# A change to a kernel

A Trainium2 kernel in raw Bass. Each change is traced through the code before it is run; then its result is given, and at the end why.

## The inputs

From the reference program:

~~~python
kernel_name = 'mk_adaln_ffn_d1_seqx_r8_59e4d1'
~~~

The reference program's inputs, by name, type and shape:

~~~text
x: float32 [16, 128, 256]
cond_2048: float32 [16, 256]
L0_cond_ada_w: float32 [256, 1536]
L0_cond_ada_b: float32 [1536]
L0_cond_qkv_w: float32 [256, 6144]
L0_cond_qkv_b: float32 [6144]
L0_cond_out_w: float32 [2048, 256]
L0_cond_out_b: float32 [256]
L0_cond_ffn_w1: float32 [256, 1024]
L0_cond_ffn_b1: float32 [1024]
L0_cond_ffn_w2: float32 [1024, 256]
L0_cond_ffn_b2: float32 [256]
L0_ffn_attn_norm_w: float32 [256]
L0_ffn_q_w: float32 [2048, 256]
L0_ffn_k_w: float32 [512, 256]
L0_ffn_v_w: float32 [512, 256]
L0_ffn_o_w: float32 [256, 2048]
L0_ffn_q_norm_w: float32 [128]
L0_ffn_k_norm_w: float32 [128]
L0_ffn_ffn_norm_w: float32 [256]
L0_ffn_gate_w: float32 [8, 256]
L0_ffn_wg: float32 [8, 176, 256]
L0_ffn_wu: float32 [8, 176, 256]
L0_ffn_wd: float32 [8, 256, 176]
~~~

## The kernel

This version passes the check below. Parts that the changes do not touch are left out, as marked.

~~~python
import concourse.bass as bass
from concourse import mybir
from contextlib import ExitStack
F32 = mybir.dt.float32
F32R = mybir.dt.float32r
BF16 = mybir.dt.bfloat16
I32 = mybir.dt.int32
U32 = mybir.dt.uint32
ALU = mybir.AluOpType
ACT = mybir.ActivationFunctionType
X = mybir.AxisListType.X
B, T, D = 16, 128, 256
P = 128
KD = D // P
GB = 4
NG = B // GB
GT = GB * T
H, DH = 16, 128
# ... lines 19 to 22 left out
E, I = 8, 176
IC = I // 2
CH = 8
BA = 12
K0 = 2 * (BA - GB) - (E - 1)
K1 = 2 * BA - (E - 1) - K0
NT = 2 * B + E - 1
K2 = NT - K0 - K1
T1, T2 = K0, K0 + K1
A_DONE = 2 * BA + E - 1
# ... lines 33 to 35 left out
SCALE = DH ** -0.5
EPS = 1e-6
KB = 1024
def program(nc, ins, out):
    ctx = ExitStack()
    with ctx:
# ... lines 42 to 53 left out
        def sem(name):
            return ctx.enter_context(nc.semaphore(name))
        xres = sb("xres", [P, B, D])
        act_t = sb("act_t", [P, KD, B * T])
        cur_hi = sb("cur_hi", [P, KD, GT], F32R)
        cur_lo = sb("cur_lo", [P, KD, GT], F32R)
# ... lines 60 to 63 left out
        ada_t = sb("ada_t", [P, 4, KD, B])
        ada_bt = sb("ada_bt", [P, 12])
        bqkv = sb("bqkv", [P, 3, H])
        b1 = sb("b1", [P, NF])
        norm_w = sb("norm_w", [P, 2, KD])
        bn = sb("bn", [P, GB, 6])
# ... lines 70 to 80 left out
        WORK = W + 128 * KB
# ... lines 82 to 98 left out
        cond_t = sb("cond_t", [P, KD, B], at=WORK + 30 * KB)
# ... lines 100 to 152 left out
        early = place["act_t"][0]
# ... lines 154 to 157 left out
        h_t = sb("h_t", [P, KD, GT], at=early)
# ... lines 159 to 163 left out
        etile = sb("etile", [P, NT], at=W + 25 * KB + 256)
        goal = sb("goal", [P, 12], U32, at=W + 25 * KB + 512)
        e16 = sb("e16", [P, E], at=W + 25 * KB + 576)
        first = sb("first", [P, 3 * E], at=W + 25 * KB + 608)
# ... lines 168 to 178 left out
        before = sb("before", [P, E, E], at=W + 27 * KB + 256)
# ... lines 180 to 190 left out
        weight = sb("weight", [P, 2, B], at=W + 31 * KB + 768)
        tile_f = sb("tile_f", [P, K2], at=W + 31 * KB + 896)
        tile_e = sb("tile_e", [P, NT], I32, at=W + 27 * KB + 768)
        e_base = sb("e_base", [P, E], at=W + 30 * KB + 896)
        acc = sb("acc", [P, E], at=W + 30 * KB + 928)
        base_i = sb("base_i", [P, NT], I32, at=W + 26 * KB)
# ... lines 197 to 199 left out
        match = sb("match", [P, 2, BA, E], at=place["gt"][0])
# ... lines 201 to 208 left out
        xt_hi = sb("xt_hi", [P, 2, KD * P], F32R, at=place["cur_hi"][0])
        xt_lo = sb("xt_lo", [P, 2, KD * P], F32R, at=place["cur_hi"][0] + 2 * KB)
        ht = sb("ht", [IC, 2, 2 * P], at=place["cur_lo"][0])
# ... lines 212 to 214 left out
        got_t = sb("got_t", [P, B, 2, D], at=W + 80 * KB)
        x0 = sb("x0", [P, B, D], at=W2 + 16 * KB)
        bank = [ctx.enter_context(nc.psum_tensor(f"bank{i}", [P, 512], F32)) for i in range(8)]
        xs_dram = nc.dram_tensor("token_scratch", (ROWS, DW), F32).ap()
        y_dram = nc.dram_tensor("expert_scratch", (B * 2 * T, D), F32).ap()
# ... lines 220 to 225 stand in the diff
        PAIR = 48
        RING0 = (PAIR - 16, PAIR, PAIR, PAIR)
        d_scratch = sem("d_scratch")
        d_gate = sem("d_gate")
        d_wq, d_wkv, d_oproj, d_rope = sem("d_wq"), sem("d_wkv"), sem("d_oproj"), sem("d_rope")
        d_w3 = [sem(f"d_w3{k}") for k in range(KD)]
        d_wd, d_router = sem("d_wd"), sem("d_router")
        d_send = [sem(f"d_send{c}") for c in range(3)]
        SENT = 16 * 2 * GB
# ... lines 235 to 241 stand in the diff
        w_lo1p = sem("w_lo1p")
        def lo1(c, i):
            return (w_lo1p, 3 * c + i + 1) if c < 2 else (w_lo1, 3 * (c - 2) + i + 1)
        w_hi2, w_lo2 = sem("w_hi2"), sem("w_lo2")
        n_bn, n_st, n_ve, n_rs, n_xn, n_tp, n_ev = (
# ... lines 247 to 252 stand in the diff
            sem(f"a_{x}") for x in ("q", "k", "v", "mx", "ex", "ri", "pn", "pt", "oh", "ol"))
        r_gb, r_b, r_mul, r_x = sem("r_gb"), sem("r_b"), sem("r_mul"), sem("r_x")
        f_up, f_dp, f_g, f_h, f_l = (sem(f"f_{x}") for x in ("up", "dp", "g", "h", "l"))
        w_ohi3, w_olo3 = sem("w_ohi3"), sem("w_olo3")
        w_hi3, w_lo3, g_tab = sem("w_hi3"), sem("w_lo3"), sem("g_tab")
        g_kp, g_vp, g_qp, g_tp, g_qtp, g_op, g_pvp, g_ktp, g_sp = (
            sem(f"g_{x}") for x in ("kp", "vp", "qp", "tp", "qtp", "op", "pvp", "ktp", "sp"))
        g_ex, g_ksq, g_sq, g_ph, g_vh, g_qt, g_oh, g_kt = (
            sem(f"g_{x}") for x in ("ex", "ksq", "sq", "ph", "vh", "qt", "oh", "kt"))
        g_x, g_mx, g_nb, g_kb, g_qb, g_ks, g_kr, g_ss, g_ri, g_ol = (
            sem(f"g_{x}") for x in ("x", "mx", "nb", "kb", "qb", "ks", "kr", "ss", "ri", "ol"))
        g_ka, g_rk, g_kv, g_qr, g_rq, g_qv, g_pn = (
            sem(f"g_{x}") for x in ("ka", "rk", "kv", "qr", "rq", "qv", "pn"))
        w_hi4, w_lo4 = sem("w_hi4"), sem("w_lo4")
        e_xp, e_xh, e_xl, e_gu, e_sg, e_h, e_hp, e_hh, e_dp, e_o = (
            sem(f"e_{x}") for x in ("xp", "xh", "xl", "gu", "sg", "h", "hp", "hh", "dp", "o"))
        t_lg, t_ex, t_v0, t_v, t_cb = (
            sem(f"t_{x}") for x in ("lg", "ex", "v0", "v", "cb"))
# ... lines 271 to 276 stand in the diff
        S_PLACE = [s + GS for s in S_PLACE0]
        S_LIST = (S_PLACE[1] + L0, S_PLACE[2] + L1, S_PLACE[3] + L2)
        S_WEIGHT, S_WEIGHT1 = S_LIST[2] + 3, S_LIST[2] + 6
        sent = [(d_send[0], SENT), (d_send[0], 2 * SENT), (d_send[1], SENT), (d_send[2], SENT)]
# ... lines 281 to 304 left out
        def attention2(step, expert=None):
            for u in range(4 * GB):
                step(Step(0, u, True))
            for g in range(1, NG):
                for u in range(4 * GB):
                    step(Step(g, u, False))
            for u in DRAIN:
# ... lines 312 to 317 stand in the diff
        def pair_part(c, i):
            hs, cs = slice(2 * c, 2 * c + 2), slice(2 * DH * c, 2 * DH * (c + 1))
            if i == 0:
                return [w[:, hs].rearrange("p h c k d -> p (h c k d)") for w in (wqk_lo, wqk_raw, wqk_hi)]
# ... lines 322 to 329 left out
        def _(sp):
            def load_x(g):
                sp.dma_start(xres[:, g * GB:(g + 1) * GB, :],
                             ins["x"][g * GB:(g + 1) * GB].rearrange("b t d -> t b d")).then_inc(d_x[g], 16)
            def load_pair(c):
                hs, cs = slice(2 * c, 2 * c + 2), slice(2 * DH * c, 2 * DH * (c + 1))
# ... lines 336 to 346 stand in the diff
            load_x(1)
            for c in range(2, H // 2):
                load_pair(c)
            sp.dma_start(b1[:], ins["b1"]).then_inc(d_small, 16)
            sp.dma_start(norm_w[:], ins["norm_w"]).then_inc(d_small, 16)
            sp.dma_start(obias[:], ins["out_b"].partition_broadcast(P)).then_inc(d_small, 16)
            for g in range(2, NG):
                load_x(g)
# ... lines 355 to 357 left out
            sp.wait_ge(n_tp, 2 * NG)
            sp.dma_start(gate[:], gates_dram[0:GB, 0, :].partition_broadcast(P)).then_inc(d_gate, 16)
            for g in range(1, NG):
                sp.wait_ge(n_tp, 2 * (NG + g))
                sp.dma_start(gate[:], gates_dram[bass.ds(g * GB, GB), 0, :].partition_broadcast(P)).then_inc(d_gate, 16)
            sp.wait_ge(a_kp, 3 * H + 8)
            sp.dma_start(w1_raw[:], ins["w1"]).then_inc(d_w1, 16)
            sp.dma_start(w2_raw[:], ins["w2"]).then_inc(d_w2, 16)
            sp.wait_ge(a_vp, NG * H)
            sp.dma_start(wkv_raw[:], ins["wkv"]).then_inc(d_wkv, 16)
            sp.dma_start(wq_raw[:], ins["wq"]).then_inc(d_wq, 16)
            sp.wait_ge(a_op, NG * H)
            sp.dma_start(wo2_raw[:], ins["wo2"]).then_inc(d_oproj, 16)
            sp.dma_start(rope[:], ins["qk_norm"].partition_broadcast(P)).then_inc(d_rope, 16)
            sp.dma_start(cos_sin[:], ins["cos_sin"]).then_inc(d_rope, 16)
            sp.wait_ge(r_b, BIASED)
            sp.dma_start(obias[:], ins["b2"].partition_broadcast(P)).then_inc(d_small, 16)
            sp.wait_ge(n_tp, 2 * (2 * NG))
            sp.dma_start(gate[:], gates_dram[0:GB, 1, :].partition_broadcast(P)).then_inc(d_gate, 16)
            for g in range(1, NG):
                sp.wait_ge(n_tp, 2 * (2 * NG + g))
                sp.dma_start(gate[:], gates_dram[bass.ds(g * GB, GB), 1, :].partition_broadcast(P)).then_inc(d_gate, 16)
            sp.wait_ge(f_up, NG * NF)
            sp.wait_ge(f_dp, NG * NF)
            sp.dma_start(w3_raw[0][:], ins["w3"][0]).then_inc(d_w3[0], 16)
            sp.dma_start(rw[:], ins["rw"]).then_inc(d_router, 16)
            sp.dma_start(w_row[:], ins["w_row"].partition_broadcast(P)).then_inc(d_router, 16)
# ... lines 385 to 387 left out
            sp.wait_ge(c_lo, KD * 3 * NG)
            sp.dma_start(w3_raw[1][:], ins["w3"][1]).then_inc(d_w3[1], 16)
            def load_tile(i):
                if i == 0:
                    sp.wait_ge(g_vp, B)
                    sp.wait_ge(s_v, S_LIST[0])
                    sp.wait_ge(*sent[1])
                if i == T1:
                    sp.wait_ge(s_v, S_LIST[1])
                    sp.wait_ge(*sent[2])
                if i == T2:
                    sp.wait_ge(s_v, S_LIST[2])
# ... lines 400 to 404 left out
                sp.dma_start(xs[:, i % NX], xs_dram[bass.ds(at, P)]).then_inc(d_ring[i % NX], 16)
            def load_result(b):
                if b == 0:
                    sp.wait_ge(g_op, NG * 4 * GB)
                if b in (0, BA):
                    last = (A_DONE if b == 0 else NT) - 1
                    for s in range(NO):
                        sp.wait_ge(d_eo[s], 16 * ((last - s) // NO + 1))
# ... lines 413 to 419 stand in the diff
                    sp.wait_ge(g_sp, NG * 4 * GB)
                    sp.wait_ge(g_pvp, NG * 4 * GB)
                sp.dma_start(x0[:, g * GB:(g + 1) * GB],
                             ins["x"][g * GB:(g + 1) * GB].rearrange("b t d -> t b d")).then_inc(d_x[g], 16)
# ... lines 424 to 427 left out
            sp.dma_start(wd[:], ins["wd"]).then_inc(d_wd, 16)
            for i in range(NX - 1, NT):
                load_tile(i)
                if i in (12, 15, 18, 21):
# ... lines 432 to 442 stand in the diff
        def _(pool):
            nc.gpsimd.memset(neg_half[:], -0.5).then_inc(consts, 1)
            nc.gpsimd.memset(ident[:], 0.0).then_inc(consts, 1)
# ... lines 446 to 449 left out
            def norm(n, rms=False):
                pool.wait_ge(n_st, n + 1)
                nc.gpsimd.tensor_tensor(vare[:], mv[:, :, 1], eps[:, 0:GB], ALU.add).then_inc(n_ve, 1)
                if rms:
                    nc.gpsimd.tensor_tensor(mean2[:], mv[:, :, 0], mv[:, :, 0], ALU.mult).then_inc(n_m2, 1)
# ... lines 455 to 461 left out
            for c, i in ((c, i) for c in range(2) for i in range(3)):
                lo, raw, hi = pair_part(c, i)
                if c == 0 and i == 1:
                    pool.wait_ge(c_lo, KD)
                pool.wait_ge(w_hi1, 3 * c + i + 1)
                nc.gpsimd.tensor_tensor(lo, raw, hi.bitcast(F32), ALU.subtract).then_inc(w_lo1p, 1)
            def sequence_bias(g, b):
                pool.wait_ge(d_small, 16 * 3)
                pool.wait_ge(d_gate, 16 * (g + 1))
                if b > 0:
                    pool.wait_ge(r_b, GB * g + b)
                nc.gpsimd.tensor_tensor(gb1[:], gate[:, b], obias[:], ALU.mult).then_inc(r_gb, 1)
                xs = xres[:, bass.ds(g * GB + b, 1), :].rearrange("p a d -> p (a d)")
                pool.wait_ge(r_gb, GB * g + b + 1)
                nc.gpsimd.tensor_tensor(xs, xs, gb1[:], ALU.add).then_inc(r_b, 1)
            def gated_bias(g):
                pool.wait_ge(d_small, 16 * 4)
                pool.wait_ge(d_gate, 16 * (NG + g + 1))
                if g > 0:
                    pool.wait_ge(r_b, BIASED + g)
                nc.gpsimd.tensor_tensor(gb2[:], gate[:], obias[:].unsqueeze(1).broadcast_to([P, GB, D]),
                                        ALU.mult).then_inc(r_gb, 1)
            def add_bias(g):
                pool.wait_ge(r_gb, BIASED + g + 1)
                xg = xres[:, g * GB:(g + 1) * GB]
                nc.gpsimd.tensor_tensor(xg, xg, gb2[:], ALU.add).then_inc(r_b, 1)
            def normalise(n, h):
                pool.wait_ge(a_ri, n + 1)
                nc.gpsimd.tensor_tensor(p1[:, h % 2], p1[:, h % 2],
                                        rinv[:, h % 2].unsqueeze(2).broadcast_to([P, GB, T]),
                                        ALU.mult).then_inc(a_pn, 1)
            def attention1(g, first):
                for h in range(H):
# ... lines 495 to 504 left out
                    if g == NG - 1 and h == 12:
                        pool.wait_ge(w_hi2, 1)
                        nc.gpsimd.tensor_tensor(w1_lo[:, 0:NF // 2], w1_raw[:, 0:NF // 2],
                                                w1_hi[:, 0:NF // 2].bitcast(F32), ALU.subtract).then_inc(w_lo2, 1)
# ... lines 509 to 522 left out
            def send(r, j):
                b, k = j // 2, j % 2
                if j == 0:
                    if r == 0:
                        pool.wait_ge(d_scratch, 32)
                    pool.wait_ge(s_v, S_PLACE[r])
# ... lines 529 to 546 left out
            def step(s):
# ... lines 548 to 563 left out
                if s.live(3):
                    pool.wait_ge(g_ri, n - 2)
                    nc.gpsimd.tensor_tensor(p2[:, (s.u - 3) % 2], p2[:, (s.u - 3) % 2],
                                            rinv[:, (s.u - 3) % 2].unsqueeze(2).broadcast_to([P, REP, T]),
                                            ALU.mult).then_inc(g_pn, 1)
# ... lines 569 to 587 left out
                if s.g == NG - 1 and W31_STEP <= s.u < W31_STEP + 4:
                    for t in (2 * (s.u - W31_STEP), 2 * (s.u - W31_STEP) + 1):
                        pool.wait_ge(w_hi4, E + t + 1)
                        nc.gpsimd.tensor_tensor(w3_lo[1][:, t], w3_raw[1][:, t], w3_hi[1][:, t].bitcast(F32),
                                                ALU.subtract).then_inc(w_lo4p, 1)
# ... lines 593 to 611 left out
            def add_input(g):
                pool.wait_ge(d_x[g], 32)
                if g == 0:
                    pool.wait_ge(g_x, B)
                if g == NG - 1:
# ... lines 617 to 622 stand in the diff
            attention2(step, expert)
            for i in range(FIRST, NT + 3):
                if i == 9 - TILES:
                    for j in range(2 * GB):
                        send(NG - 1, j)
# ... lines 628 to 633 stand in the diff
                act.wait_ge(t_v0, 2 * r + 2)
                nc.scalar.activation(probs[:], probs[:], ACT.Exp).then_inc(t_ex, 1)
            def cur_ahead(g, k):
                act.wait_ge(n_ev, 2 * (NG + g + 2))
                nc.scalar.activation(ffn_in[(g + 1) % 2][0][:, k], act_t[:, k, bass.ds((g + 1) % NG * GT, GT)],
                                     ACT.Copy).then_inc(c_hi, 1)
            def cur(c, g):
                for k in range(KD):
                    nc.scalar.activation(cur_hi[:, k], act_t[:, k, bass.ds(g * GT, GT)], ACT.Copy).then_inc(c_hi, 1)
            def split_pair(c):
# ... lines 644 to 646 left out
                else:
                    act.wait_ge(d_ring[c], PAIR)
                if c == 4:
                    act.wait_ge(ada_p, 2)
                    act.wait_ge(ada_s, 9)
# ... lines 652 to 672 stand in the diff
                if not isinstance(n, int) or n >= 2:
                    act.wait_ge(a_tp, n - 1)
                for b in range(GB):
                    last = nc.scalar.activation(p1[:, h % 2, b], bank[3][:, b * T:(b + 1) * T], ACT.Exp,
                                                bias=nmax[:, h % 2, b:b + 1], accum_out=rsum[:, h % 2, b:b + 1])
                last.then_inc(a_ex, 1)
            def o_hi(n, h):
# ... lines 680 to 682 left out
                nc.scalar.activation(o1_hi[:, h % 2], bank[5][:], ACT.Identity,
                                     bias=bqkv[:, 2, h:h + 1]).then_inc(a_oh, 1)
            def attention1(g, first):
                for h in range(H):
                    n = g * H + h
                    if h == 0 and not first:
                        act.wait_ge(n_ev, 2 * (g + 1))
# ... lines 690 to 696 left out
                    nc.scalar.activation(q1[:, h % 2], bank[0][:], ACT.Identity, scale=SCALE,
                                         bias=bqkv[:, 0, h:h + 1]).then_inc(a_q, 1)
# ... lines 699 to 705 left out
                    nc.scalar.activation(v1[:, h // 2 % 2, h % 2 * 2:h % 2 * 2 + 2],
                                         bank[2][:].rearrange("p (b d) -> p b d", b=2), ACT.Copy).then_inc(a_v, 1)
# ... lines 708 to 711 left out
            def split2(weights, half):
# ... lines 713 to 716 left out
                nc.scalar.activation(hi[:, fs], raw[:, fs], ACT.Copy).then_inc(w_hi2, 1)
# ... lines 718 to 722 left out
            def split3(c):
                act.wait_ge(d_wkv, 16)
                nc.scalar.activation(wkv_hi[:, :, bass.ds(c * 256, 256)], wkv_raw[:, :, bass.ds(c * 256, 256)],
                                     ACT.Copy).then_inc(w_hi3, 1)
                act.wait_ge(d_wq, 16)
                nc.scalar.activation(wq_hi[:, :, bass.ds(c * 512, 512)], wq_raw[:, :, bass.ds(c * 512, 512)],
                                     ACT.Copy).then_inc(w_hi3, 1)
            def split_out(c):
                act.wait_ge(d_oproj, 16)
                nc.scalar.activation(wo2_hi[:, bass.ds(c * 4, 4)], wo2_raw[:, bass.ds(c * 4, 4)],
                                     ACT.Copy).then_inc(w_ohi3, 1)
            n = NG * H
            act.wait_ge(n_ev, 2 * (NG + 1))
# ... lines 736 to 741 left out
            def h_round(m, f, first):
# ... lines 743 to 745 left out
                nc.scalar.activation(h_hi[:, f % 2], hf[:, f % 2], ACT.Copy).then_inc(f_h, 1)
# ... lines 747 to 773 left out
            def step(s):
                n, new_seq = s.n, s.new() and s.kv == 0
                if s.u == 0:
                    if not s.first:
                        act.wait_ge(n_ev, 2 * (2 * NG + s.g + 1))
# ... lines 779 to 783 left out
                if s.live(3):
# ... lines 785 to 787 left out
                    for j in range(REP):
                        last = nc.scalar.activation(p2[:, (s.u - 3) % 2, j], bank[3][:, j * T:(j + 1) * T], ACT.Exp,
                                                    scale=rq[:, (s.u - 3) % 4, j:j + 1],
# ... lines 791 to 793 left out
                if new_seq:
# ... lines 795 to 797 left out
                    nc.scalar.activation(ksq[:], bank[1][:], ACT.Square, scale=SCALE).then_inc(g_ksq, 1)
                if s.new():
# ... lines 800 to 802 left out
                    nc.scalar.activation(sq[:], bank[0][:], ACT.Square, scale=SCALE).then_inc(g_sq, 1)
                if s.u == 12 and not s.first:
                    router_exp(s.g - 1)
                if s.live(5):
# ... lines 807 to 809 left out
                    nc.scalar.activation(o2_hi[:], bank[6][:], ACT.Copy).then_inc(g_oh, 1)
                if s.live(1):
# ... lines 812 to 814 left out
                    nc.scalar.activation(q_t[:, (s.u - 1) % 2], bank[4][:], ACT.Copy).then_inc(g_qt, 1)
                if s.live(4):
# ... lines 817 to 819 left out
                    nc.scalar.activation(pt2[:], bank[5][:], ACT.Copy).then_inc(g_ph, 1)
                if new_seq:
# ... lines 822 to 826 left out
                    nc.scalar.activation(v2[:, s.b % 2], bank[2][:], ACT.Copy).then_inc(g_vh, 1)
                if s.new() and s.kv == 1:
# ... lines 829 to 831 left out
                    nc.scalar.activation(k_t[:, s.b % 2], bank[1][:], ACT.Copy).then_inc(g_kt, 1)
                if s.first and s.u == 3:
                    split_out(NG - 1)
                if s.first and W3_STEP <= s.u < W3_STEP + E:
                    act.wait_ge(d_w3[0], 16)
                    nc.scalar.activation(w3_hi[0][:, s.u - W3_STEP], w3_raw[0][:, s.u - W3_STEP], ACT.Copy).then_inc(w_hi4, 1)
                if s.g == NG - 1 and W31_STEP <= s.u < W31_STEP + 4:
                    act.wait_ge(d_w3[1], 16)
                    for t in (2 * (s.u - W31_STEP), 2 * (s.u - W31_STEP) + 1):
                        nc.scalar.activation(w3_hi[1][:, t], w3_raw[1][:, t], ACT.Copy).then_inc(w_hi4, 1)
# ... lines 842 to 845 left out
            def x_hi(i):
# ... lines 847 to 849 left out
                nc.scalar.activation(xt_hi[:, i % 2], bank[0][:, 0:D], ACT.Copy).then_inc(e_xh, 1)
# ... lines 851 to 855 left out
            def h_out(i):
# ... lines 857 to 859 left out
                nc.scalar.activation(ht[:, i % 2], bank[3][0:IC, 0:D], ACT.Copy).then_inc(e_hh, 1)
            def expert_out(i):
                act.wait_ge(e_dp, i + 1)
                if i == 0:
                    act.wait_ge(g_qr, NG * 4 * GB)
                    act.wait_ge(g_ss, NG * 4 * GB)
# ... lines 866 to 871 stand in the diff
            def expert(i):
                if i == 7 - TILES:
                    row_half(4 * NG - 1, 1, bank[7])
                if i < NT:
# ... lines 876 to 878 left out
                if 0 <= i - 1 < NT:
# ... lines 880 to 882 left out
                if 0 <= i - 2 < NT:
                    h_out(i - 2)
                if 0 <= i - 3 < NT:
                    expert_out(i - 3)
# ... lines 887 to 892 stand in the diff
                for b in range(GB):
                    last = nc.vector.bn_stats(bn[:, b], xres[:, bass.ds(g * GB + b, 1), :].rearrange("p a d -> p (a d)"))
                last.then_inc(n_bn, 1)
            def norm_sums():
                for b in range(GB):
                    last = nc.vector.bn_aggr(mv[:, b], bn[:, b])
                last.then_inc(n_st, 1)
            def norm_apply(n, g):
                dve.wait_ge(n_rs, n + 1)
                for b in range(GB):
                    last = nc.vector.tensor_scalar(xn[:, b], xres[:, bass.ds(g * GB + b, 1), :].rearrange("p a d -> p (a d)"),
                                                   mv[:, b, 0:1], rstd[:, b:b + 1], ALU.subtract, ALU.mult)
                last.then_inc(n_xn, 1)
            def norm_apply_rms(n, g):
                dve.wait_ge(n_rs, n + 1)
                for b in range(GB):
                    last = nc.vector.tensor_scalar(xn[:, b], xres[:, bass.ds(g * GB + b, 1), :].rearrange("p a d -> p (a d)"),
                                                   rstd[:, b:b + 1], None, ALU.mult)
                last.then_inc(n_xn, 1)
            def norm_rows(n, g):
                dve.wait_ge(n_rs, n + 1)
                dve.wait_ge(d_router, 32)
                for b in range(GB):
                    last = nc.vector.scalar_tensor_tensor(
                        out=rows[:, b, 0:D], in0=xres[:, bass.ds(g * GB + b, 1), :].rearrange("p a d -> p (a d)"),
                        scalar=rstd[:, b:b + 1], in1=w_row[:], op0=ALU.mult, op1=ALU.mult)
                last.then_inc(n_xn, 1)
            def rows_turned(n, g, k, src):
                dve.wait_ge(n_tp, 2 * n + k + 1)
                nc.vector.tensor_copy(h_t[:, k], src[:]).then_inc(n_ev, 1)
            def norm_weight(n, g, k, kind, src):
                dve.wait_ge(n_tp, 2 * n + k + 1)
                nc.vector.tensor_scalar(span(act_t, k, g), src[:], norm_w[:, kind, k:k + 1], None,
                                        ALU.mult).then_inc(n_ev, 1)
            def norm_ada(n, g, k, kind, src):
                dve.wait_ge(n_tp, 2 * n + k + 1)
                for b in range(GB):
                    last = nc.vector.tensor_scalar(span(act_t, k, g, b, 1), src[:, b * T:(b + 1) * T],
                                                   ada_t[:, 2 * kind + 1, k, bass.ds(g * GB + b, 1)],
                                                   ada_t[:, 2 * kind, k, bass.ds(g * GB + b, 1)], ALU.mult, ALU.add)
                last.then_inc(n_ev, 1)
            def routing_part(r, part, src=None):
                p = probs[:]
                wide = [P, GB, E]
                if part == 0:
# ... lines 938 to 941 left out
                    nc.vector.tensor_tensor(p, lg, r4[:, 0].unsqueeze(2).broadcast_to(wide), ALU.subtract).then_inc(t_v0, 1)
# ... lines 943 to 949 left out
                if part == 1:
# ... lines 951 to 955 left out
                    inc(nc.vector.tensor_tensor(p, p, r4[:, 2].unsqueeze(2).broadcast_to(wide), ALU.mult))
# ... lines 957 to 977 left out
                if part == 4:
# ... lines 979 to 988 left out
                    nc.vector.tensor_tensor(comb[:, bass.ds(r * GB, GB), :], p, r4[:, 1].unsqueeze(2).broadcast_to(wide),
                                            ALU.mult).then_inc(t_cb, 1)
            def place_rows(r, part):
                sl, tw = slot[:, r * GB:(r + 1) * GB], two[:, :, r * GB:(r + 1) * GB]
                done = [S_PLACE0[r] + part]
                def after():
                    dve.wait_ge(s_v, done[0])
                def inc(i):
                    done[0] += 1
                    i.then_inc(s_v, 1)
# ... lines 999 to 1021 left out
            def list_steps(p):
# ... lines 1023 to 1026 left out
                def after():
                    dve.wait_ge(s_v, done[0])
                def inc(i):
                    done[0] += 1
                    i.then_inc(s_v, 1)
# ... lines 1032 to 1083 left out
                def addresses():
                    after()
                    inc(nc.vector.tensor_tensor(
                        ah[:], ps[:], end[:, 0:m - 1].unsqueeze(1).broadcast_to([P, k, m - 1]), ALU.mult))
# ... lines 1088 to 1093 left out
                    inc(nc.vector.tensor_scalar(base_i[:, at:at + k], tile_f[:, 0:k], float(P), None, ALU.mult))
                def consumed():
                    if p < 2:
                        inc(nc.vector.tensor_scalar(full[:], skip[:, 0:E], -1.0, float(k), ALU.mult, ALU.add))
# ... lines 1098 to 1104 left out
            def weights(b0, n, after, inc):
# ... lines 1106 to 1110 left out
                inc(nc.vector.tensor_tensor(
                    mt, mt, comb[:, b0:b0 + n].unsqueeze(1).broadcast_to([P, 2, n, E]), ALU.mult))
                after()
                inc(nc.vector.tensor_reduce(weight[:, :, b0:b0 + n], mt, X, ALU.add))
            def seq_weights(b0, n, s0):
                done = [s0]
                def after():
                    dve.wait_ge(s_v, done[0])
                def inc(i):
                    done[0] += 1
                    i.then_inc(s_v, 1)
                after()
                weights(b0, n, after, inc)
            def cur_rest_ahead(g, k):
                hi, lo = ffn_in[(g + 1) % 2]
                dve.wait_ge(c_hi, KD * (NG + g + 1) + k + 1)
                nc.vector.tensor_tensor(lo[:, k], act_t[:, k, bass.ds((g + 1) % NG * GT, GT)], hi[:, k].bitcast(F32),
                                        ALU.subtract).then_inc(c_lo, 1)
            def cur_rest(c, g):
                for k in range(KD):
                    dve.wait_ge(c_hi, KD * c + k + 1)
                    nc.vector.tensor_tensor(cur_lo[:, k], act_t[:, k, bass.ds(g * GT, GT)], cur_hi[:, k].bitcast(F32),
                                            ALU.subtract).then_inc(c_lo, 1)
            def residual_scale(r, j):
# ... lines 1135 to 1138 left out
                nc.vector.tensor_tensor(gate[:, 2 * j:2 * j + 2], bank[6 + j][:].rearrange("p (b d) -> p b d", b=2),
                                        gate[:, 2 * j:2 * j + 2], ALU.mult).then_inc(r_mul, 1)
            def residual_add(r, g):
                if r >= NG:
                    dve.wait_ge(r_b, BIASED + r - NG + 1)
                for j in range(2):
                    xs = xres[:, bass.ds(g * GB + 2 * j, 2), :]
                    dve.wait_ge(r_mul, 2 * r + j + 1)
                    nc.vector.tensor_tensor(xs, xs, gate[:, 2 * j:2 * j + 2], ALU.add).then_inc(r_x, 1)
            def ada_vectors(chunks):
                for i, c in chunks:
                    for k in range(KD):
                        nc.vector.tensor_scalar(ada_t[:, i, k], bank[7][:, (i * KD + k) * B:(i * KD + k + 1) * B],
                                                ada_bt[:, c * KD + k:c * KD + k + 1], float(i % 2),
                                                ALU.add, ALU.add).then_inc(ada_s, 1)
            def split_part(c, i):
                lo, raw, hi = pair_part(c, i)
# ... lines 1156 to 1170 stand in the diff
                                        negate=True).then_inc(a_mx, 1)
            def p_t(n):
                dve.wait_ge(a_tp, n + 1)
                if not isinstance(n, int) or n >= 1:
# ... lines 1175 to 1179 left out
            def o_lo(n, h):
                dve.wait_ge(a_oh, n + 1)
                nc.vector.scalar_tensor_tensor(out=o1_lo[:, h % 2], in0=bank[5][:], scalar=bqkv[:, 2, h:h + 1],
                                               in1=o1_hi[:, h % 2].bitcast(F32), op0=ALU.add,
                                               op1=ALU.subtract).then_inc(a_ol, 1)
            def attention1(g, first):
                for h in range(H):
# ... lines 1187 to 1193 stand in the diff
                    if job and job.part == 0:
                        if first:
                            dve.wait_ge(d_x[job.g], 16)
                        else:
# ... lines 1198 to 1210 left out
                    if job and job.part == 0:
                        norm_stats(job.g)
                        dve.wait_ge(n_bn, job.n + 1)
# ... lines 1214 to 1219 left out
                    nc.vector.tensor_scalar(k1[:, h % 2], bank[1][:], bqkv[:, 1, h:h + 1], None, ALU.add).then_inc(a_k, 1)
# ... lines 1221 to 1235 left out
            def split2(weights, half):
# ... lines 1237 to 1240 left out
                nc.vector.tensor_tensor(lo[:, fs], raw[:, fs], hi[:, fs].bitcast(F32), ALU.subtract).then_inc(w_lo2, 1)
# ... lines 1242 to 1244 left out
            def split3(c):
                for i, (lo, hi, raw, w) in enumerate(((wkv_lo, wkv_hi, wkv_raw, 256), (wq_lo, wq_hi, wq_raw, 512))):
                    cols = bass.ds(c * w, w)
                    dve.wait_ge(w_hi3, 2 * c + i + 1)
                    nc.vector.tensor_tensor(lo[:, :, cols], raw[:, :, cols], hi[:, :, cols].bitcast(F32),
                                            ALU.subtract).then_inc(w_lo3, 1)
            def split_out(c):
                tiles = bass.ds(c * 4, 4)
                dve.wait_ge(w_ohi3, c + 1)
                nc.vector.tensor_tensor(wo2_lo[:, tiles], wo2_raw[:, tiles], wo2_hi[:, tiles].bitcast(F32),
                                        ALU.subtract).then_inc(w_olo3, 1)
# ... lines 1256 to 1262 left out
            def h_rest(m, f, first):
# ... lines 1264 to 1268 left out
                nc.vector.tensor_tensor(h_lo[:, f % 2], hf[:, f % 2], h_hi[:, f % 2].bitcast(F32),
                                        ALU.subtract).then_inc(f_l, 1)
            def ffn1(g, first):
                done = NG - 1 if first else g - 1
                for f in range(NF):
                    m = g * NF + f
                    if f == 4:
                        dve.wait_ge(n_bn, 2 * NG + g)
# ... lines 1277 to 1304 left out
                    if f == 6:
                        split3(g)
                        if first:
                            dve.wait_ge(d_rope, 32)
                            for i in range(4):
                                nc.vector.scalar_tensor_tensor(out=rope[:, i], in0=rope[:, i], scalar=SCALE if i < 2 else 1.0,
                                                               in1=cos_sin[:, i % 2], op0=ALU.mult,
                                                               op1=ALU.mult).then_inc(g_tab, 1)
# ... lines 1313 to 1326 left out
            def rotate(out_cos, out_sin, src, table, cos_free, sin_free, done):
# ... lines 1328 to 1334 left out
                nc.vector.tensor_tensor(out_sin.rearrange("p (h c d) -> p h c d", c=2, d=DH // 2),
                                        src.rearrange("p (h c d) -> p h c d", c=2, d=DH // 2)[:, :, ::-1, :],
                                        rope[:, table + 1].rearrange("p (c d) -> p c d", c=2).unsqueeze(1)
                                        .broadcast_to([P, 4, 2, DH // 2]), ALU.mult).then_inc(done, 1)
            list0, list1, list2 = list_steps(0), list_steps(1), list_steps(2)
            def step(s):
# ... lines 1341 to 1350 left out
                if s.first and s.u == 14:
# ... lines 1352 to 1355 left out
                    nc.vector.tensor_scalar(e_base[:], iota[:, 0:E], float(CAP), None, ALU.mult).then_inc(g_tab, 1)
# ... lines 1357 to 1367 left out
                if s.live(3):
# ... lines 1369 to 1373 left out
                    nc.vector.tensor_tensor(nb[:, (s.u - 3) % 2], nmax[:, (s.u - 3) % 2], rq[:, (s.u - 3) % 4],
                                            ALU.mult).then_inc(g_nb, 1)
# ... lines 1376 to 1382 left out
                if s.u == 7:
                    dve.wait_ge(n_bn, prev + 1)
                if s.first and s.u == 1:
                    rotate_queries()
                if s.new() and s.kv == 1:
# ... lines 1388 to 1390 left out
                    nc.vector.tensor_tensor(kh, kh, rk[:].unsqueeze(2).broadcast_to([P, HKV, DH]),
                                            ALU.mult).then_inc(g_kr, 1)
# ... lines 1393 to 1415 left out
                if s.live(5):
                    dve.wait_ge(g_oh, n - 4)
                    nc.vector.tensor_tensor(o2_lo[:], bank[6][:], o2_hi[:].bitcast(F32), ALU.subtract).then_inc(g_ol, 1)
# ... lines 1419 to 1449 left out
                if s.first and W3_STEP <= s.u < W3_STEP + E:
                    t = s.u - W3_STEP
                    dve.wait_ge(w_hi4, t + 1)
                    nc.vector.tensor_tensor(w3_lo[0][:, t], w3_raw[0][:, t], w3_hi[0][:, t].bitcast(F32),
                                            ALU.subtract).then_inc(w_lo4, 1)
                if s.u == 4 * GB + 5:
                    dve.wait_ge(g_x, B)
                    nc.vector.bn_stats(bn[:, GB - 1], xres[:, B - 1]).then_inc(n_bn, 1)
                    dve.wait_ge(n_bn, 4 * NG)
# ... lines 1459 to 1469 left out
                if s.u == 4 * GB + 4:
                    dve.wait_ge(g_x, B - 1)
                    for b in range(GB - 1):
                        nc.vector.bn_stats(bn[:, b], xres[:, BA + b])
            def x_lo(i):
# ... lines 1475 to 1477 left out
                nc.vector.tensor_tensor(xt_lo[:, i % 2], bank[0][:, 0:D],
                                        xt_hi[:, i % 2].bitcast(F32), ALU.subtract).then_inc(e_xl, 1)
            def goals(i):
                c = i % NX
                if i in (0, T1, T2):
                    dve.wait_ge(s_v, S_LIST[(0, T1, T2).index(i)])
                nc.vector.scalar_tensor_tensor(out=goal[:, i % 12:i % 12 + 1], in0=xs[:, c, D:D + 1], scalar=etile[:, i:i + 1],
                                               in1=xs[:, c, D + 1:DW], op0=ALU.not_equal, op1=ALU.add).then_inc(s_goal, 1)
            def hidden(i):
# ... lines 1487 to 1489 left out
                nc.vector.tensor_tensor(h3[:, i % 2], sg[:, i % 2], bank[1 + i % 2][:, I:2 * I],
                                        ALU.mult).then_inc(e_h, 1)
            def result(b):
                xb = xres[:, b]
                dve.wait_ge(r_in, b // GB + 1)
                dve.wait_ge(s_v, S_WEIGHT if b < BA else S_WEIGHT1)
# ... lines 1496 to 1502 stand in the diff
            def expert(i):
                if i == 7 - TILES:
                    rows_turned(last_norm, NG - 1, 0, bank[6])
# ... lines 1506 to 1511 left out
                if i < NT:
# ... lines 1513 to 1521 left out
                if 0 <= i - 1 < NT:
# ... lines 1523 to 1529 left out
                    list2[3]()
                    list2[4]()
                if i == 13 - TILES:
# ... lines 1533 to 1545 stand in the diff
            def norm_transposes(n, k, dst):
                src = xn if n < 3 * NG else rows
                for b in range(GB):
                    last = pe.transpose(dst[:, b * T:(b + 1) * T], src[:, b, k * P:(k + 1) * P], ident[:])
                last.then_inc(n_tp, 1)
            def ada_columns(chunks):
                for i, c in chunks:
                    for k in range(KD):
                        for j in range(KD):
                            last = pe.matmul(bank[7][:, (i * KD + k) * B:(i * KD + k + 1) * B],
                                             ada_w[:, j, c * D + k * P:c * D + (k + 1) * P], cond_t[:, j],
                                             start=(j == 0), stop=(j == KD - 1))
                return last
            def idle_turns(count):
                for i in range(count):
# ... lines 1561 to 1573 stand in the diff
            def project(dst, h, c, new=None):
                for k in range(KD):
                    input_tile(new, k)
                    for i, (l, r) in enumerate(split_products(wqk_hi[:, h, c, k], wqk_lo[:, h, c, k],
                                                              cur_hi[:, k], cur_lo[:, k])):
# ... lines 1579 to 1618 left out
            def attention1(g, first):
                for h in range(H):
# ... lines 1621 to 1632 left out
                    def pair_values(j):
                        bs = slice((h % 2 * 2 + j) * T, (h % 2 * 2 + j + 1) * T)
                        for k in range(KD):
                            for i, (l, r) in enumerate(split_products(cur_hi[:, k, bs], cur_lo[:, k, bs],
# ... lines 1637 to 1641 left out
                    if late:
# ... lines 1643 to 1646 left out
                        pe.wait_ge(n_ev, 2 * past.n + past.part - 1)
# ... lines 1648 to 1712 left out
            def ffn1(g, first):
                for f in range(3 if first else 0, NF):
# ... lines 1715 to 1729 left out
                    if f == 6:
# ... lines 1731 to 1734 left out
                        pe.wait_ge(n_ev, 2 * (2 * NG + g - 1))
# ... lines 1736 to 1748 left out
            def router_product(r, dst):
                pe.wait_ge(d_router, 32)
                pe.wait_ge(n_ev, 2 * (3 * NG + r + 1))
# ... lines 1752 to 1766 left out
            def step(s):
                n, new_seq = s.n, s.new() and s.kv == 0
                def keys_queries():
                    if new_seq:
                        if s.had(4):
                            pe.wait_ge(g_kt, s.seq)
                        if s.u == 12:
                            pe.wait_ge(n_ev, 2 * (3 * NG + s.g))
# ... lines 1775 to 1798 left out
                def values():
# ... lines 1800 to 1805 left out
                    if s.u == 0 and s.g >= 2:
                        pe.wait_ge(s_v, S_PLACE0[s.g - 2] + 1)
# ... lines 1808 to 2015 left out
~~~

## The check

Each version is built for the chip and then run in the instruction-level simulator with its race detector on. The run must end, and the outputs must be finite and agree with the reference within bounds. A version can fail by a data race, a semaphore race, a deadlock, NaN or inf, wrong values, a read of memory that it has not written, or a refusal by the build. The simulator fills memory that was never written with NaN and refuses most reads of bytes that still belong to an earlier tile.

## Change 1, to the kernel above

~~~diff
--- before.py
+++ after.py
@@ -220,6 +220,7 @@
         gates_dram = nc.dram_tensor("gates_scratch", (B, 2, D), F32).ap()
         d_x = [sem(f"d_x{g}") for g in range(NG)]
         d_first, d_small = sem("d_first"), sem("d_small")
+        d_half, d_cond = sem("d_half"), sem("d_cond")
         d_ada1, d_ada2, d_bg = sem("d_ada1"), sem("d_ada2"), sem("d_bg")
         d_ring = [sem(f"d_ring{c}") for c in range(H // 2)]
         d_pair0 = sem("d_pair0")
@@ -235,7 +236,7 @@
         d_eo = [sem(f"d_eo{s}") for s in range(6)]
         d_w1, d_w2 = sem("d_w1"), sem("d_w2")
         got_at = [(d_w1, 16), (d_w2, 16), (d_wq, 16), (d_wkv, 16), (d_oproj, 16), (d_ada1, 16), (d_ada2, 16), (d_rope, 32),
-                  (d_first, 48), (d_gate, 16 * 2 * NG), (d_router, 32), (d_wd, 16)] + [(d, PAIR) for d in d_ring[4:8]]
+                  (d_first, 32), (d_gate, 16 * 2 * NG), (d_router, 32), (d_wd, 16)] + [(d, PAIR) for d in d_ring[4:8]]
         d_out = sem("d_out")
         consts, ada_p, ada_s, bq_s = sem("consts"), sem("ada_p"), sem("ada_s"), sem("bq_s")
         w_hi1, w_lo1 = sem("w_hi1"), sem("w_lo1")
@@ -247,6 +248,7 @@
             sem(f"n_{x}") for x in ("bn", "st", "ve", "rs", "xn", "tp", "ev"))
         n_m2 = sem("n_m2")
         c_hi, c_lo = sem("c_hi"), sem("c_lo")
+        c_first = [sem(f"c_first{k}") for k in range(KD)]
         a_qp, a_kp, a_vp, a_sp, a_tp, a_pvp, a_op = (
             sem(f"a_{x}") for x in ("qp", "kp", "vp", "sp", "tp", "pvp", "op"))
         a_q, a_k, a_v, a_mx, a_ex, a_ri, a_pn, a_pt, a_oh, a_ol = (
@@ -271,6 +273,8 @@
         s_rank, s_v = sem("s_rank"), sem("s_v")
         w_lo4p, s_goal = sem("w_lo4p"), sem("s_goal")
         r_in, m_y = sem("r_in"), sem("m_y")
+        m_w, m_p = sem("m_w"), sem("m_p")
+        POOLED = 2
         RV = 11
         GS, L0, L1, L2 = 7, 18, 21, 18
         S_PLACE0 = (0, GS, 2 * GS + L0, 3 * GS + L0 + L1)
@@ -312,6 +316,7 @@
                 step(Step(NG - 1, u, False))
                 if expert and u >= DRAIN[TILES]:
                     expert(u - DRAIN[TILES])
+        FETCHED = A_DONE + 6
         W3_STEP = 5
         W31_STEP = 13
         BIASED = GB * NG
@@ -336,11 +341,11 @@
                 sp.dma_start(wqk_raw[:, hs], ins["wqk"][:, hs]).then_inc(d_ring[c] if c else d_pair0, 16)
                 sp.dma_start(wv_raw[:, :, cs], ins["wv"][:, :, cs]).then_inc(d_ring[c], 16)
                 sp.dma_start(wo_raw[:, hs], ins["wo"][:, hs]).then_inc(d_ring[c], 16)
-            load_x(0)
-            sp.dma_start(cond_t[:], ins["cond_t"]).then_inc(d_first, 16)
+            sp.dma_start(xres[:, 0:2, :], ins["x"][0:2].rearrange("b t d -> t b d")).then_inc(d_x[0], 16)
+            sp.dma_start(cond_t[:], ins["cond_t"]).then_inc(d_cond, 16)
             sp.dma_start(ada_bt[:], ins["ada_bt"]).then_inc(d_first, 16)
+            load_pair(0)
             sp.dma_start(bqkv[:], ins["bqkv"]).then_inc(d_first, 16)
-            load_pair(0)
             load_pair(1)
             sp.dma_start(ada_w[:, :, 2 * D:], ins["ada_w"][:, :, 2 * D:]).then_inc(d_ada2, 16)
             sp.dma_start(ada_bg[:], ins["ada_bg"]).then_inc(d_bg, 16)
@@ -413,7 +418,10 @@
                 sp.dma_start(got_t[:, b], y_dram[2 * T * b:2 * T * (b + 1)].rearrange("(t k) d -> t k d", k=2)
                              ).then_inc(got_at[b][0], 16)
             def store_result(b):
-                sp.wait_ge(m_y, 2 * b + 2)
+                if b < POOLED:
+                    sp.wait_ge(m_p, 2 * b + 2)
+                else:
+                    sp.wait_ge(m_y, 2 * (b - POOLED) + 2)
                 sp.dma_start(out[b], xres[:, b]).then_inc(d_out, 16)
             def load_input(g):
                 if g == 0:
@@ -432,11 +440,16 @@
                     load_input((i - 12) // 3)
             for b in range(BA):
                 load_result(b)
-            for b in range(BA - 3):
+            for b in range(POOLED, 6):
                 store_result(b)
+            store_result(0)
+            for b in range(6, 9):
+                store_result(b)
+            store_result(1)
+            store_result(9)
             for b in range(BA, B):
                 load_result(b)
-            for b in range(BA - 3, B):
+            for b in range(10, B):
                 store_result(b)
             sp.wait_ge(d_out, 16 * B)
         @block.gpsimd
@@ -617,6 +630,13 @@
                     pool.wait_ge(n_xn, 4 * NG)
                 xg = xres[:, g * GB:(g + 1) * GB]
                 nc.gpsimd.tensor_tensor(xg, xg, x0[:, g * GB:(g + 1) * GB], ALU.add).then_inc(r_in, 1)
+            def pooled_add(b, k):
+                xb = xres[:, b]
+                pool.wait_ge(m_w, 2 * b + k + 1)
+                pool.wait_ge(r_in, 1)
+                if k == 1:
+                    pool.wait_ge(m_p, 2 * b + 1)
+                nc.gpsimd.tensor_tensor(xb, xb, got_t[:, b, k], ALU.add).then_inc(m_p, 1)
             def expert(i):
                 if i >= 3:
                     deliver(i - 3)
@@ -628,6 +648,8 @@
                 expert(i)
                 if i in (20, 23, 26, 29):
                     add_input((i - 20) // 3)
+                if FETCHED + 1 <= i < FETCHED + 1 + 2 * POOLED:
+                    pooled_add((i - FETCHED - 1) // 2, (i - FETCHED - 1) % 2)
         @block.scalar
         def _(act):
             def router_exp(r):
@@ -652,21 +674,21 @@
                     act.wait_ge(d_scratch, 16)
                 nc.scalar.activation(wqk_hi[:, hs], wqk_raw[:, hs], ACT.Copy).then_inc(w_hi1, 1)
                 if c == 0:
+                    act.wait_ge(d_first, 32)
+                    nc.scalar.activation(bqkv[:, 0], bqkv[:, 0], ACT.Copy, scale=SCALE).then_inc(bq_s, 1)
                     act.wait_ge(ada_s, 4)
                     act.wait_ge(n_tp, KD)
                     for b in range(GB):
                         last = nc.scalar.activation(act_t[:, 1, b * T:(b + 1) * T], bank[1][:, b * T:(b + 1) * T], ACT.Identity,
                                                     scale=ada_t[:, 1, 1, b:b + 1], bias=ada_t[:, 0, 1, b:b + 1])
-                    last.then_inc(n_ev, 1)
-                    act.wait_ge(n_ev, KD)
-                    for k in range(KD):
-                        nc.scalar.activation(cur_hi[:, k], act_t[:, k, 0:GT], ACT.Copy).then_inc(c_hi, 1)
+                    last.then_inc(c_first[1], 1)
+                    act.wait_ge(c_first[1], 1)
+                    nc.scalar.activation(cur_hi[:, 1], act_t[:, 1, 0:GT], ACT.Copy).then_inc(c_hi, KD)
                     act.wait_ge(d_ring[0], PAIR - 16)
                 nc.scalar.activation(wv_hi[:, :, cs], wv_raw[:, :, cs], ACT.Copy).then_inc(w_hi1, 1)
                 nc.scalar.activation(wo_hi[:, hs], wo_raw[:, hs], ACT.Copy).then_inc(w_hi1, 1)
+            nc.scalar.dma_start(xres[:, 2:4, :], ins["x"][2:4].rearrange("b t d -> t b d")).then_inc(d_half, 16)
             nc.scalar.dma_start(ada_w[:, :, 0:2 * D], ins["ada_w"][:, :, 0:2 * D]).then_inc(d_ada1, 16)
-            act.wait_ge(d_first, 48)
-            nc.scalar.activation(bqkv[:, 0], bqkv[:, 0], ACT.Copy, scale=SCALE).then_inc(bq_s, 1)
             split_pair(0)
             def exps(n, h):
                 act.wait_ge(a_mx, n + 1)
@@ -866,6 +888,12 @@
                 if i >= NO:
                     act.wait_ge(d_eo[i % NO], 16 * (i // NO))
                 nc.scalar.activation(eo[:, i % NO], bank[4 + i % 2][:, 0:D], ACT.Copy).then_inc(e_o, 1)
+            def weigh(b):
+                act.wait_ge(s_v, S_WEIGHT)
+                act.wait_ge(got_at[b][0], got_at[b][1] + 16)
+                for k in range(2):
+                    nc.scalar.activation(got_t[:, b, k], got_t[:, b, k], ACT.Copy,
+                                         scale=weight[:, k, b:b + 1]).then_inc(m_w, 1)
             def row_half(n, k, src):
                 act.wait_ge(n_tp, 2 * n + k + 1)
                 nc.scalar.activation(h_t[:, k], src[:], ACT.Copy).then_inc(n_ev, 1)
@@ -887,6 +915,8 @@
             attention2(step)
             for i in range(FIRST, NT + 3):
                 expert(i)
+                if FETCHED <= i < FETCHED + POOLED:
+                    weigh(i - FETCHED)
         @block.vector
         def _(dve):
             def norm_stats(g):
@@ -1156,15 +1186,32 @@
                 dve.wait_ge(w_hi1, 3 * c + i + 1)
                 nc.vector.tensor_tensor(lo, raw, hi.bitcast(F32), ALU.subtract).then_inc(w_lo1, 1)
             dve.wait_ge(d_x[0], 16)
-            norm_stats(0)
+            for b in range(2):
+                nc.vector.bn_stats(bn[:, b], xres[:, b])
+            dve.wait_ge(d_half, 16)
+            for b in range(2, GB):
+                last = nc.vector.bn_stats(bn[:, b], xres[:, b])
+            last.then_inc(n_bn, 1)
             dve.wait_ge(n_bn, 1)
             norm_sums()
             norm_apply(0, 0)
             dve.wait_ge(ada_p, 1)
-            dve.wait_ge(d_first, 48)
+            dve.wait_ge(d_first, 16)
             ada_vectors(((0, 0), (1, 1)))
             dve.wait_ge(ada_s, 4)
-            norm_ada(0, 0, 0, 0, bank[0])
+            dve.wait_ge(n_tp, 1)
+            for b in range(GB):
+                last = nc.vector.tensor_scalar(act_t[:, 0, b * T:(b + 1) * T], bank[0][:, b * T:(b + 1) * T],
+                                               ada_t[:, 1, 0, b:b + 1], ada_t[:, 0, 0, b:b + 1], ALU.mult, ALU.add)
+            last.then_inc(c_first[0], 1)
+            dve.wait_ge(c_first[0], 1)
+            nc.vector.tensor_copy(cur_hi[:, 0], act_t[:, 0, 0:GT]).then_inc(n_ev, KD)
+            dve.wait_ge(n_ev, KD)
+            for k in range(KD):
+                if k == 1:
+                    dve.wait_ge(c_hi, KD)
+                nc.vector.tensor_tensor(cur_lo[:, k], act_t[:, k, 0:GT], cur_hi[:, k].bitcast(F32),
+                                        ALU.subtract).then_inc(c_lo, 1)
             def row_max(n, h):
                 dve.wait_ge(a_sp, n + 1)
                 nc.vector.tensor_reduce(nmax[:, h % 2], bank[3][:].rearrange("p (b s) -> p b s", b=GB), X, ALU.max,
@@ -1187,7 +1234,7 @@
                     n = g * H + h
                     job = background_norm(g, h, first)
                     past = background_norm(g, h - 1, first)
-                    if h == 0:
+                    if h == 0 and not first:
                         cur_rest(g, g)
                     if past and past.part >= 2:
                         norm_ada(past.n, past.g, past.part - 2, past.kind, bank[4])
@@ -1496,7 +1543,7 @@
                 dve.wait_ge(got_at[b][0], got_at[b][1] + 16)
                 nc.vector.scalar_tensor_tensor(out=xb, in0=got_t[:, b, 0], scalar=weight[:, 0, b:b + 1], in1=xb,
                                                op0=ALU.mult, op1=ALU.add).then_inc(m_y, 1)
-                dve.wait_ge(m_y, 2 * b + 1)
+                dve.wait_ge(m_y, 2 * (b - POOLED) + 1)
                 nc.vector.scalar_tensor_tensor(out=xb, in0=got_t[:, b, 1], scalar=weight[:, 1, b:b + 1], in1=xb,
                                                op0=ALU.mult, op1=ALU.add).then_inc(m_y, 1)
             last_norm = 4 * NG - 1
@@ -1533,13 +1580,12 @@
                     seq_weights(0, BA, S_LIST[2])
                     seq_weights(BA, GB, S_LIST[2] + 3)
             attention2(step)
-            FETCHED = A_DONE + 6
             for i in range(FIRST, NT + 3):
                 expert(i)
                 if i >= FETCHED:
-                    result(2 * (i - FETCHED))
-                    result(2 * (i - FETCHED) + 1)
-            for b in range(2 * (NT + 3 - FETCHED), B):
+                    result(POOLED + 2 * (i - FETCHED))
+                    result(POOLED + 2 * (i - FETCHED) + 1)
+            for b in range(POOLED + 2 * (NT + 3 - FETCHED), B):
                 result(b)
         @block.tensor
         def _(pe):
@@ -1561,13 +1607,13 @@
                     pe.transpose(bank[6][:, 0:P], ident[:], ident[:])
             pe.wait_ge(consts, 4)
             idle_turns(28)
-            pe.wait_ge(d_first, 48)
+            pe.wait_ge(d_cond, 16)
             pe.wait_ge(d_ada1, 16)
             ada_columns(((0, 0), (1, 1))).then_inc(ada_p, 1)
             pe.wait_ge(n_xn, 1)
             for k in range(KD):
                 norm_transposes(0, k, bank[k])
-            idle_turns(23)
+            idle_turns(21)
             def input_tile(c, k):
                 if c is not None:
                     pe.wait_ge(c_lo, KD * c + k + 1)
~~~

### Trace

1. The diff in order.
- `d_half`, `d_cond` added. `got_at[8]` becomes `(d_first, 32)`. `c_first[0..1]`, `m_w`, `m_p` and `POOLED = 2` added. `FETCHED` moves to the outer scope.
- SP head: `load_x(0)` becomes a load of `xres[:, 0:2]` on `d_x[0]`. `cond_t` goes on `d_cond`, `ada_bt` and `bqkv` on `d_first`, with `load_pair(0)` between them.
- SP tail: `store_result` waits on `m_p` for b<2 and on `m_y` otherwise, in a new store order.
- Pool: `pooled_add` on `xres[:, b]` and `got_t[:, b, k]`.
- ACT: query-bias scaling moves into `split_pair(0)`. ACT makes `act_t[:, 1]` and `cur_hi[:, 1]`, `c_hi` rises by 2, and `xres[:, 2:4]` is loaded from the ACT queue. `weigh(b)` scales `got_t` in place.
- DVE: statistics in two halves, wait `d_first` 16, own `act_t[:, 0]`, `cur_hi[:, 0]` and both `cur_lo`. `cur_rest` is skipped when first, and `result` indices are shifted.
- PE: waits `d_cond`; idle turns go from 23 to 21.

2. Input halves. DVE waits `d_x[0]` 16, then reads `xres[:, 0]` and `[:, 1]`. It waits `d_half` 16, then reads 2 and 3. Each semaphore has one early DMA. Later `load_input(0)` brings `d_x[0]` to 32, which matches `pool.wait_ge(d_x[g], 32)`. Can Pool write `xres` before the second half lands? `sequence_bias` waits `d_gate`, whose DMA follows `n_tp` of 2*NG. Those transposes follow DVE normalisation, which follows `d_half`. Ordered.

3. Conditioning. PE reads `cond_t` after `d_cond` 16, from one DMA, and `ada_w` after `d_ada1` 16. Both are full counts.

4. `d_first`. SP issues, with no wait in between: `sp.dma_start(ada_bt[:], ins["ada_bt"]).then_inc(d_first, 16)`, three DMAs of `load_pair(0)`, then `sp.dma_start(bqkv[:], ins["bqkv"]).then_inc(d_first, 16)`. DVE does `dve.wait_ge(d_first, 16)` and then `ada_vectors(((0, 0), (1, 1)))`, which reads `ada_bt[:, c * KD + k:...]`. Can 16 be reached without the whole of `ada_bt`? The semaphore totals 32 at this stage. The Trainium skill's DMA page says a DMA's 16 is made of separate increments from engines that finish independently, that completion is not FIFO per issuing engine, and that two DMAs in flight on one semaphore can fill each other's count. For example, 10 increments from `ada_bt` plus 6 from `bqkv` give 16 while six engines' shares of `ada_bt` are missing.

5. Does anything hold `bqkv` until that DVE wait has passed? SP's printed head contains only issues between the two, and `load_pair` has no wait. DVE's earlier waits are `d_x[0]`, `d_half`, `n_bn`, `n_rs` and `ada_p`. `ada_p` follows `d_cond` and `d_ada1`, neither of which covers `ada_bt`. The old wait was 48, the total of all three DMAs, so it had no such mix. The suspicion stands: different increments can meet this wait, and the `ada_bt` read is not ordered by it. By contrast, `load_pair` puts its first DMA on `d_pair0` for c=0, so that DMA is waited on alone, and `d_ring[0]` is waited at its full 32.

6. `bqkv` consumers. ACT waits `d_first` 32, the full early total, before scaling `bqkv[:, 0]`. DVE later reads `bqkv[:, 1, h]` for `k1`. Before that it waits `c_hi` KD, which ACT raises only after its wait for 32. Ordered. The later result load 8 takes `d_first` to 48, equal to `got_at[8][1] + 16`, long after both early waits.

7. First activation. DVE writes `act_t[:, 0]` after `n_tp` 1 and `ada_s` 4, waits `c_first[0]`, copies to `cur_hi[:, 0]` and raises `n_ev` by 2. It waits for 2, then writes `cur_lo[:, 0]`. ACT writes `act_t[:, 1]`, waits `c_first[1]`, writes `cur_hi[:, 1]` and raises `c_hi` by 2. DVE waits `c_hi` 2 before `cur_lo[:, 1]`. The totals of `n_ev`, `c_hi` and `c_lo` are 2 each, as before, so later thresholds hold. Here `n_ev` 2 no longer covers ACT's read of bank 1. `c_lo` 2 does, since it follows `c_hi` 2. `project` calls `input_tile(new, k)`, but the order of the first projections into banks 0 and 1 is left out. A projection of both k tiles into bank 0 first would close it.

8. Does ACT's wait order form a cycle? ACT raises `w_hi1` to 1, waits `d_first`, then `ada_s` 4 and `n_tp` 2. DVE reaches `ada_s` 4 through PE's `ada_p`, whose weights were requested by ACT before `split_pair(0)`. Pool's i=1 part waits `c_lo` 2, which needs none of Pool's later parts. No cycle.

9. Tail counts. A_DONE = 24+7 = 31, NT = 39, FETCHED = 37, and the loops end at i=41. ACT weighs b=0 at 37 and b=1 at 38, so `m_w` reaches 4. Pool at 38, 39, 40, 41 does (0,0), (0,1), (1,0), (1,1), waiting `m_w` 1, 2, 3, 4. The k=1 calls wait `m_p` 1 and 3. SP waits `m_p` 2 for b=0 and 4 for b=1. DVE does 2,3 at i=37, 8,9 at i=40 and 10,11 at i=41, then 12 to 15. For b=2 the inner wait is `m_y` 1 and the store wait is 2. For b=15 they are 27 and 28. All match.

10. Tail blocking. At i=37 ACT waits for `got_t[:, 0]`, whose load needs outputs of tiles to 30. ACT made tile 30's output at i=33, and Pool delivered it at i=33. SP loads 0 to 11 before any store, and results 2 to 11 need no later load. Store 9's own wait needs DVE i=40, store 1 just before it needs Pool i=41, and load 12 follows. No cycle appears. Slots of `xs` rest on left-out lines.

11. Tail data. `weigh` waits `S_WEIGHT` and the load's full count, then writes only `got_t[:, 0:2]`, which DVE no longer touches. Pool waits `m_w` and `r_in` 1 before adding, in SBUF only, so Pool meets no PSUM operand. Copy with a per-partition scale is a scale the ScalarE page allows. `weight` is fp32 `[P, 1]` per slice. The result x + w0*y0 + w1*y1 is unchanged.

12. Ranking. The riskiest fault is also the earliest: `dve.wait_ge(d_first, 16)` with two unordered DMAs on `d_first`. It would first be seen as a semaphore race. A data race on `ada_bt` is its consequence. The remaining doubt is whether the detector treats DMAs of one queue as completing in order, which the DMA page denies. Other places closed, apart from the projection order left out. The forecast is a semaphore race.

Verdict before the run: it fails with a semaphore race (chance of passing: 24 in 100).

### Result

The version failed with a semaphore race.

~~~text
SemaphoreRace: DVE (I-5534) waits for semaphore $104 d_first >= 16, which can be met by SP (I-213) (incremented it to 16) and also by SP (I-217) (incremented it to 32): on hardware the wait may pass after either.
~~~

## Trying a fix

Step 4 names it: DVE's I-5534 waits for `d_first` 16, which I-213 (`ada_bt`, to 16) or I-217 (`bqkv`, to 32) can meet. `ada_bt` moves to `d_cond`, waited for at 32; `bqkv` keeps `d_first`, and the counts of ACT and `got_at` drop to 16.

~~~diff
--- before.py
+++ after.py
@@ -237,5 +237,5 @@
         d_w1, d_w2 = sem("d_w1"), sem("d_w2")
         got_at = [(d_w1, 16), (d_w2, 16), (d_wq, 16), (d_wkv, 16), (d_oproj, 16), (d_ada1, 16), (d_ada2, 16), (d_rope, 32),
-                  (d_first, 32), (d_gate, 16 * 2 * NG), (d_router, 32), (d_wd, 16)] + [(d, PAIR) for d in d_ring[4:8]]
+                  (d_first, 16), (d_gate, 16 * 2 * NG), (d_router, 32), (d_wd, 16)] + [(d, PAIR) for d in d_ring[4:8]]
         d_out = sem("d_out")
         consts, ada_p, ada_s, bq_s = sem("consts"), sem("ada_p"), sem("ada_s"), sem("bq_s")
@@ -344,5 +344,5 @@
             sp.dma_start(xres[:, 0:2, :], ins["x"][0:2].rearrange("b t d -> t b d")).then_inc(d_x[0], 16)
             sp.dma_start(cond_t[:], ins["cond_t"]).then_inc(d_cond, 16)
-            sp.dma_start(ada_bt[:], ins["ada_bt"]).then_inc(d_first, 16)
+            sp.dma_start(ada_bt[:], ins["ada_bt"]).then_inc(d_cond, 16)
             load_pair(0)
             sp.dma_start(bqkv[:], ins["bqkv"]).then_inc(d_first, 16)
@@ -675,5 +675,5 @@
                 nc.scalar.activation(wqk_hi[:, hs], wqk_raw[:, hs], ACT.Copy).then_inc(w_hi1, 1)
                 if c == 0:
-                    act.wait_ge(d_first, 32)
+                    act.wait_ge(d_first, 16)
                     nc.scalar.activation(bqkv[:, 0], bqkv[:, 0], ACT.Copy, scale=SCALE).then_inc(bq_s, 1)
                     act.wait_ge(ada_s, 4)
@@ -1197,5 +1197,5 @@
             norm_apply(0, 0)
             dve.wait_ge(ada_p, 1)
-            dve.wait_ge(d_first, 16)
+            dve.wait_ge(d_cond, 32)
             ada_vectors(((0, 0), (1, 1)))
             dve.wait_ge(ada_s, 4)
@@ -1608,5 +1608,5 @@
             pe.wait_ge(consts, 4)
             idle_turns(28)
-            pe.wait_ge(d_cond, 16)
+            pe.wait_ge(d_cond, 32)
             pe.wait_ge(d_ada1, 16)
             ada_columns(((0, 0), (1, 1))).then_inc(ada_p, 1)
~~~

Both waits on `d_cond` now ask for 32, the total of its two DMAs, so no partial mix can pass. `d_first` has one early DMA; result load 8 takes it to 32, which `got_at[8][1] + 16` expects. No semaphore is added and no issue order changes. The risk left is a second fault that the early stop hid, in the first projections or the tail, or a left-out wait on `d_first`. Chance of passing: 80 in 100.

The patched version passed the check.

The run confirms that no race remains on `d_first` or `d_cond` in the simulator; the patched version was not run on a chip. It does not test the hunks apart. The patch cures the fault but orders more than needed: PE, which reads only `cond_t` and `ada_w` there, now waits for `ada_bt` too. That gives up part of the split of the old wait for 48. DVE's wait for `d_cond` 32 repeats an order that `ada_p` already gives.

## Why change 1 failed

The deciding rule is the one that the Trainium skill's DMA page gives: one semaphore for each slot in flight. A wait for the total of all the transfers on a semaphore is safe as well, since no mix of parts can reach it. Of two +16 DMAs on one semaphore, the one that a wait for 16 did not count is harmless only if its increment is ordered after the wait or after the increment that was counted; the `bqkv` load had neither order. The passing kernel was protected by waiting for 48, the total of its three early `d_first` loads.

By that page a chip could be harmed too: `ada_vectors` could read `ada_bt` before all of it landed. Not run.

The trace in hindsight. The forecast of the trace was right, and steps 4 and 5 decided it. The message settles step 12's doubt: the checker does not take one queue's DMAs as completing in order. Step 5's remark that the `d_pair0` load "is waited on alone" rests on a left-out wait. Step 7 left the first projection order open, and step 10 the `xs` slots, so step 12 was wrong to call every place but the projection order closed. The patched version touches neither, and its passing run raised no complaint about them, which settles nothing for a chip. The trace named no second fault, and the run showed none.

To carry over. When a change lowers a wait from a semaphore's full total to a part of it, check that every increment that the wait does not count is ordered after the wait or after the increments that it counts; if a DMA's is not, give that DMA its own semaphore, or move it to one whose waits all ask for the new total, and recompute later bases such as `got_at`.
